# A change to a kernel

A Trainium2 kernel in Tile. Each change is traced through the code before it is run; then its result is given, and at the end why.

## The inputs

From the reference program:

~~~python
kernel_name = 'mk_xattn_ffn_d1_seqx_r4_2a1544'
~~~

The reference program's inputs, by name, type and shape:

~~~text
x: float32 [16, 100, 512]
ctx_2048: float32 [16, 361, 512]
L0_xattn_Wq: float32 [512, 512]
L0_xattn_bq: float32 [512]
L0_xattn_Wkv: float32 [512, 1024]
L0_xattn_bkv: float32 [1024]
L0_xattn_Wp: float32 [512, 512]
L0_xattn_bp: float32 [512]
L0_ffn_w13: float32 [2816, 512]
L0_ffn_w2: float32 [512, 1408]
L0_ffn_norm_w: float32 [1408]
~~~

## The kernel

This version passes the check below. Parts that the changes do not touch are left out, as marked.

~~~python
import math
from contextlib import ExitStack
import concourse.bass as bass
import concourse.tile as tile
from concourse import mybir
from concourse.masks import make_identity
from concourse._compat import with_exitstack
F32 = mybir.dt.float32
F32R = mybir.dt.float32r
F16 = mybir.dt.float16
BF16 = mybir.dt.bfloat16
I8 = mybir.dt.int8
U8 = mybir.dt.uint8
AF = mybir.ActivationFunctionType
ALU = mybir.AluOpType
AX = mybir.AxisListType
PSUM = bass.MemoryType.PSUM
DRAM = bass.MemoryType.DRAM
P = 128
C = 512
H = 16
HD = 32
NQ = 1600
NK = 5776
KB = 126
NB = 46
NKP = NB * KB
NT = 13
G = 4
HID = 1408
NF = 11
LN255 = math.log(255.0)
MAGIC = 12582912.0
LAG = 3
WHEN = {
# ... lines 36 to 40 left out
KEYS = ((1, 3, 5, 7, 9, 11), (13, 15, 17, 19, 21, 23), (25, 27, 29, 31, 33, 35), (37, 39, 41, 43, 45, 48))
CHUNKS = ((1536, 1024, 1536, 1024, 656), (1024, 1536, 1024, 1536, 656))
@with_exitstack
def xattn_ffn(ctx: ExitStack, tc: tile.TileContext, xin, ctxt, wq, bq, wkv, bkv, wp, bp, w13, w2, nw, out):
    nc = tc.nc
    qscale = 1.0 / math.sqrt(HD)
    dram = ctx.enter_context(tc.tile_pool(name="dram", bufs=1, space=DRAM))
    const = ctx.enter_context(tc.tile_pool(name="const", bufs=1))
    o_dram = dram.tile([NQ, 3 * P], F32, name="o_dram")
    x1_dram = dram.tile([NQ, C], F32, name="x1_dram")
    q_dram = dram.tile([C, NT * P], BF16, name="q_dram")
    ident_f = const.tile([P, P], F32, name="ident_f")
    make_identity(nc, ident_f)
    ident_b = const.tile([P, P], BF16, name="ident_b")
    nc.vector.tensor_copy(ident_b, ident_f)
    ones_f = const.tile([P, P], F32, name="ones_f")
    nc.vector.memset(ones_f, 1.0)
    ones_m = const.tile([P, P], F32R, name="ones_m")
    ones_l = const.tile([P, P], F32R, name="ones_l")
    with tc.tile_pool(name="mask", bufs=1) as mask:
        mrow = mask.tile([P, P], F32, name="mrow")
# ... lines 62 to 67 left out
    ones_r = const.tile([2, P], F32R, name="ones_r")
    nc.vector.tensor_copy(ones_r, ones_f[0:2, :])
    neg1 = const.tile([P, 1], F16, name="neg1")
    nc.vector.memset(neg1, -1.0)
    magic = const.tile([P, 1], F32, name="magic")
    nc.vector.memset(magic, MAGIC)
    eps_t = const.tile([P, 1], F32, name="eps_t")
    nc.vector.memset(eps_t, 1e-5)
    def bias_parts(f, dst, p0=0):
        m0, m1 = (ident_f[p0 : p0 + 2, p0 + i : p0 + i + 1] for i in (0, 1))
        nc.vector.tensor_copy(dst, f)
        nc.vector.tensor_tensor(f, f, dst.bitcast(F32), ALU.subtract)
        nc.vector.tensor_scalar(f, f, m1, None, ALU.mult)
        nc.vector.scalar_tensor_tensor(dst, dst.bitcast(F32), m0, f, ALU.mult, ALU.add)
    def split(raw, hi, lo, eng):
        nc.scalar.copy(hi, raw)
        eng.tensor_tensor(lo, raw, hi.bitcast(F32), ALU.subtract)
    sv_all = const.tile([P, 4], F32, name="sv_all")
    og = const.tile([P, NT, 2 * HD], F32, name="og")
    ends = ctx.enter_context(tc.tile_pool(name="ends", bufs=1, side="right"))
    kb1 = ends.tile([P, NB * P // 2], F32, name="kb1")
    gen = ctx.enter_context(ExitStack())
    genp = gen.enter_context(tc.tile_pool(name="genp", bufs=1, side="right"))
    kb0 = genp.tile([P, NB * P // 2], F32, name="kb0")
    vraw = genp.tile([P, NB + 4, P], F32, name="vraw")
    kints = [b.bitcast(BF16).rearrange("p (t c) -> p t c", c=P) for b in (kb0, kb1)]
    early = ctx.enter_context(tc.tile_pool(name="early", bufs=1))
    window = early.ring(38656)
    v8 = window.tile([P, NB, P], I8, name="v8")
    stack = [window.tile([P, 8, 3 * HD], BF16, name=f"stack{i}") for i in range(2)]
    qTs, kTs = [], []
    for i in range(2):
        qTs.append(window.tile([3 * HD, NQ], BF16, name=f"qT{i}"))
        kTs.append(window.tile([3 * HD, NKP], BF16, name=f"kT{i}"))
    att = ctx.enter_context(ExitStack())
    main = att.enter_context(tc.tile_pool(name="main", bufs=1))
    bkv_r = main.tile([P, 2 * P], F32R, name="bkv_r")
    qs = main.tile([P, NT, H], F32, name="qs")
    nqs = main.tile([P, NT, H], F32, name="nqs")
    qsp = main.tile([P, H // 2], F32, name="qsp")
    nqsp = main.tile([P, H // 2], F32, name="nqsp")
    usum = main.tile([P, 2, 50], F32, name="usum")
    ring = att.enter_context(tc.tile_pool(name="ring", bufs=2))
    codes = [main.tile([P, NB, P], F16, name=f"codes{i}") for i in range(2)]
# ... lines 112 to 118 left out
    batch = {}
    fin = {}
    exp_ = {}
    live = False
    def load(g, t):
        if g < H // G and t < NB:
            cbs[g, t] = genp.tile([P, 4, P], F32, name=f"cb_{g}_{t}", tag="cb", bufs=3)
            nc.scalar.dma_start(cbs[g, t], ctxt[:, t])
    def prefetch(g, i):
        if i < 4:
            if i == 0:
                wts_g[g] = genp.tile([P, 4, 2 * P], F32, name=f"wkv_{g}", tag="wkv", bufs=1)
            nc.scalar.dma_start(wts_g[g][:, i, :], wkv[:, g, i, :])
        if i:
            load(g, i - 1)
    def first_max(t):
        if t % 2 == 0:
            batch["am", 0, t // 2] = ring.tile([P, 2, G], F32, name=f"am_0_{t}", tag="am", bufs=3)
        nc.vector.tensor_reduce(
            batch["am", 0, t // 2][:, t % 2, :],
            batch["pp", 0, t][:, P:].rearrange("p (h d) -> p h d", d=HD),
            AX.X,
            ALU.max,
            apply_absolute_value=True,
        )
    def first_keep(t):
        pp = batch.pop(("pp", 0, t))
        k = NB + t % 4
        nc.scalar.copy(vraw[:, t : k + 1 : k - t, :], pp.rearrange("p (two c) -> p two c", two=2))
    def unit_pe(g, t, kb):
        if t == 0 and kb == 0:
            kint[g] = kints[g % 2]
            ks[g] = ring.tile([P, NB, G], F32, name=f"ks_{g}", tag="ks")
        if kb == 0 and t % 2 == 0:
            batch["pp", g] = psa.tile([P, 2, 2 * P], F32, name=f"pp_{g}_{t}", tag="pp")
        pp = batch["pp", g][:, t % 2, :]
        nc.tensor.matmul(pp, cbs[g, t][:, kb, :], wts_g[g][:, kb, :], start=(kb == 0), stop=False)
        if kb == 3:
            nc.tensor.matmul(
# ... lines 158 to 160 left out
                start=False,
                stop=True,
            )
    def pair_max(g, u):
        batch["am", g, u] = ring.tile([P, 2, G], F32, name=f"am_{g}_{u}", tag="am", bufs=3)
        nc.vector.tensor_reduce(
            batch["am", g, u],
            batch["pp", g][:, :, P:].rearrange("p t (h d) -> p t h d", d=HD),
            AX.X,
            ALU.max,
            apply_absolute_value=True,
        )
    def pair_keep(g, u):
        pp = batch.pop(("pp", g))
        k = NB // 2 + u % 2
        nc.scalar.copy(
            vraw.rearrange("p (u t) c -> p u t c", t=2)[:, u : k + 1 : k - u],
            pp.rearrange("p t (two c) -> p two t c", two=2),
        )
    def keys_scale(g, u):
        (nc.gpsimd if live else nc.vector).tensor_scalar(
            ks[g][:, 2 * u : 2 * u + 2, :], batch.pop(("am", g, u)), 1.0 / 127.0, 1e-8, ALU.mult, ALU.max
        )
    def keys_inverse(g, u):
        batch["rs", g, u] = ring.tile([P, 2, G], F32, name=f"rs_{g}_{u}", tag="rs", bufs=3)
        nc.vector.reciprocal(batch["rs", g, u], ks[g][:, 2 * u : 2 * u + 2, :])
    def keys_round(g, u):
        k = NB + (2 * u) % 4
        kv = vraw[:, k : k + 2, :].rearrange("p t (h d) -> p (t h) d", d=HD)
        nc.gpsimd.tensor_tensor(
            kv,
            kv,
            batch.pop(("rs", g, u)).rearrange("p t h -> p (t h)").unsqueeze(2).broadcast_to([P, 2 * G, HD]),
            ALU.mult,
        )
        mb = magic.unsqueeze(1).broadcast_to([P, 2, P])
        nc.gpsimd.tensor_tensor(vraw[:, k : k + 2, :], vraw[:, k : k + 2, :], mb, ALU.add)
        nc.gpsimd.tensor_tensor(kint[g][:, 2 * u : 2 * u + 2, :], vraw[:, k : k + 2, :], mb, ALU.subtract)
    def values_max(g, t0):
        t1 = min(t0 + (4 if live else 8), NB)
        if t0 == 0:
            fin["vm"] = genp.tile([P, P], F32, name=f"vm_{g}", tag="vm", bufs=1)
        vm = fin["vm"] if t0 == 0 else genp.tile([P, P], F32, name=f"vp_{g}_{t0}", tag="vp", bufs=1)
        nc.vector.tensor_reduce(
            vm, vraw[:, t0:t1, :].rearrange("p t c -> p c t"), AX.X, ALU.max, apply_absolute_value=True
        )
        if t0:
            nc.vector.tensor_tensor(fin["vm"], fin["vm"], vm, ALU.max)
    def values_turn(g, pool):
        fin["pt"] = pool.tile([P, P], F32, name=f"vmt_{g}", tag="tr")
        nc.tensor.transpose(fin["pt"], fin["vm"], ident_f)
    def values_scale(g):
        vmx = genp.tile([P, 1], F32, name=f"vmx_{g}", tag="vmx", bufs=1)
        nc.vector.reduce_max(vmx, fin["pt"], axis=AX.X)
        nc.vector.tensor_scalar(sv_all[:, g : g + 1], vmx, 1.0 / 127.0, 1e-8, ALU.mult, ALU.max)
        fin["rsv"] = genp.tile([P, 1], F32, name=f"rsv_{g}", tag="rsv", bufs=1)
        nc.vector.reciprocal(fin["rsv"], sv_all[:, g : g + 1])
    def values_diag(g):
        fin["diag"] = genp.tile([P, P], F32, name=f"diag_{g}", tag="vm", bufs=1)
        nc.gpsimd.tensor_scalar(fin["diag"], ident_f, fin["rsv"], None, ALU.mult)
    def values_spread(g, pool):
        fin["pb"] = pool.tile([P, P], F32, name=f"rsvb_{g}", tag="tr")
        nc.tensor.matmul(fin["pb"], ones_f, fin["diag"], start=True, stop=True)
    def values_keep(g):
        fin["rsvb"] = genp.tile([P, P], F32, name=f"rsvs_{g}", tag="vp", bufs=1)
        nc.scalar.copy(fin["rsvb"], fin["pb"])
    def values_divide(g, t0, t1, c0=0, c1=P):
        v = vraw[:, t0:t1, c0:c1]
        by = fin["rsvb"][:, c0:c1].unsqueeze(1).broadcast_to([P, t1 - t0, c1 - c0])
        (nc.gpsimd if live else nc.vector).tensor_tensor(v, v, by, ALU.mult)
    def values_round(g, t0, t1, c0=0, c1=P):
        nc.scalar.copy(v8[:, t0:t1, c0:c1], vraw[:, t0:t1, c0:c1])
    def next_stack():
        exp_["n"] = exp_.get("n", 0) + 1
        return stack[exp_["n"] % 2]
    def keys_split(h, c0, parts=(0, 1, 2)):
        g, hh = divmod(h, G)
        n = min(8, NB - c0)
        if 0 in parts:
            if c0 == 0:
                kT[h] = kTs[h % 2]
            exp_["st", h, c0] = next_stack()
            exp_["kd", h, c0] = ring.tile([P, 8, HD], F32, name=f"kd_{h}_{c0}", tag="kd", bufs=1)
            ki = kint[g][:, c0 : c0 + n, hh * HD : (hh + 1) * HD]
            sc_ = ks[g][:, c0 : c0 + n, hh : hh + 1].broadcast_to([P, n, HD])
        kd = exp_["kd", h, c0][:, :n, :]
        st = [exp_["st", h, c0][:, :n, i * HD : (i + 1) * HD] for i in range(3)]
        if 0 in parts:
            nc.gpsimd.tensor_tensor(kd, ki, sc_, ALU.mult)
            nc.gpsimd.tensor_tensor(st[0], ki, sc_, ALU.mult)
        if 1 in parts:
            nc.gpsimd.tensor_tensor(st[1], kd, st[0], ALU.subtract)
            nc.gpsimd.tensor_tensor(kd, kd, st[0], ALU.subtract)
        if 2 in parts:
            nc.gpsimd.tensor_tensor(st[2], kd, st[1], ALU.subtract)
    def keys_turn(h, c0, pool):
        n = min(8, NB - c0)
        st = exp_.pop(("st", h, c0))
        pt = exp_["pt", h, c0] = pool.tile([3 * HD, 8, P], BF16, name=f"kt_{h}_{c0}", tag="tr")
        for b in range(n):
            nc.tensor.transpose(pt[:, b, :], st[:, b, :], ident_b)
    def keys_keep(h, c0):
        n = min(8, NB - c0)
        nc.scalar.copy(
            kT[h][:, c0 * KB : (c0 + n) * KB].rearrange("p (b k) -> p b k", k=KB), exp_.pop(("pt", h, c0))[:, :n, 2:]
        )
    def query_load(h, c0=0, c1=NQ):
        qT[h] = qTs[h % 2]
        for r in range(3):
            nc.scalar.dma_start(qT[h][r * HD : (r + 1) * HD, c0:c1], q_dram[h * HD : (h + 1) * HD, c0:c1])
    def values_copy(h, i):
        hh = h % G
        if i == 0:
            v16[h] = ring.tile([P, NB, HD], F16, name=f"v16_{h}", tag="v16")
        b0, b1 = (0, NB // 2) if i == 0 else (NB // 2, NB)
        nc.gpsimd.tensor_copy(v16[h][:, b0:b1, :], v8[:, b0:b1, hh * HD : (hh + 1) * HD])
    def values_sum(h, pool):
        ps = exp_["vs", h] = pool.tile([NB, HD], F32, name=f"vs_{h}", tag="tr")
        for d in range(HD):
            nc.tensor.matmul(ps[:, d : d + 1], v16[h][:, :, d], neg1, start=True, stop=True)
    def values_sum_keep(h):
        ps = exp_.pop(("vs", h))
        exp_["s32", h] = ring.tile([NB, HD], F32, name=f"s32_{h}", tag="s32", bufs=1)
        exp_["row0", h] = ring.tile([NB, HD], F16, name=f"row0_{h}", tag="row0", bufs=1)
        nc.scalar.copy(exp_["s32", h], ps)
        nc.scalar.copy(exp_["row0", h], exp_["s32", h])
        nc.scalar.dma_start(v16[h][0:1, :, :], exp_["row0", h])
    def values_rest(h):
        r = exp_["row1", h] = ring.tile([NB, HD], F16, name=f"row1_{h}", tag="row1", bufs=1)
        nc.gpsimd.tensor_tensor(r, exp_.pop(("s32", h)), exp_.pop(("row0", h)), ALU.subtract)
    def values_rest_keep(h):
        nc.scalar.dma_start(v16[h][1:2, :, :], exp_.pop(("row1", h)))
    CH = (480, 480, 448)
    order = [(c, i, kb) for c in range(3) for i in (0, 1) for kb in range(4)]
    def slot(k):
        if k < 11:
            return k % 6 if k < 8 else k - 5
        return 6 + ((k - 11) % 6 if k < 23 else (k - 23) % 5)
    def staging(k, w):
        i = slot(k)
        if i < 6:
            return kb1[:, i * CH[0] : i * CH[0] + w]
        i -= 6
        if i < 3:
            return last["wp"][:, i, :w]
        return (last["x"], last["x3"], last["gq"])[i - 3][:, :w]
    def piece_load(k, eng=nc.scalar):
        if k < 24:
            c, i, kb = order[k]
            c0 = i * HID + sum(CH[:c])
            eng.dma_start(staging(k, CH[c]), w13[:, kb, c0 : c0 + CH[c]])
        else:
            eng.dma_start(staging(k, C), w2[:, k - 24, :])
    def piece_high(k):
        c, i, kb = order[k] if k < 24 else (3, 0, k - 24)
        nc.scalar.copy(last_w[c][0][:, i * 4 + kb, :], staging(k, (*CH, C)[c]))
    def piece_low(k, eng=nc.gpsimd):
        c, i, kb = order[k] if k < 24 else (3, 0, k - 24)
        hi, lo = (m[:, i * 4 + kb, :] for m in last_w[c])
        eng.tensor_tensor(lo, staging(k, (*CH, C)[c]), hi.bitcast(F32), ALU.subtract)
# ... lines 321 to 323 left out
    with (
        tc.tile_pool(name="pro", bufs=2) as pro,
        tc.tile_pool(name="pps", bufs=1, space=PSUM) as pps,
        tc.manual_schedule(),
    ):
        wkh = pro.tile([P, 4, 2 * P], F32R, name="wkh", bufs=1)
        wkl = pro.tile([P, 4, 2 * P], F32R, name="wkl", bufs=1)
        wqh = pro.tile([P, 4, C], F32R, name="wqh", bufs=1)
        wql = pro.tile([P, 4, C], F32R, name="wql", bufs=1)
        bkv_f = pro.tile([P, 2 * P], F32, name="bkv_f", bufs=1)
        bq_r = pro.tile([2, C], F32R, name="bq_r", bufs=1)
        parts = {}
        pairs = {}
        def staged(name, src, rows=P):
            raw = parts[name] = pro.tile([P, C], F32, name=name, tag="raw", bufs=6)
            nc.sync.dma_start(raw[0:rows], src)
        def context(t):
            if t < NB:
                staged(f"cr_{t}", ctxt[:, t].rearrange("p k c -> p (k c)"))
        def context_high(t):
            raw = parts[f"cr_{t}"].rearrange("p (k c) -> p k c", c=P)
            parts["h", t] = pro.tile([P, 4, P], F32R, name=f"ch_{t}", tag="ch", bufs=3)
            nc.scalar.copy(parts["h", t], raw)
        def context_low(t):
            raw = parts.pop(f"cr_{t}").rearrange("p (k c) -> p k c", c=P)
            lo = parts["l", t] = pro.tile([P, 4, P], F32R, name=f"cl_{t}", tag="cl", bufs=3)
            (nc.vector if t % 3 else nc.gpsimd).tensor_tensor(lo, raw, parts["h", t].bitcast(F32), ALU.subtract)
        def first_unit(t):
            hi, lo = parts.pop(("h", t)), parts.pop(("l", t))
            pp = batch["pp", 0, t] = pps.tile([P, 2 * P], F32, name=f"pp_0_{t}", tag="pp", bufs=4)
            for kb in range(4):
                for a, b in ((hi, wkh), (hi, wkl), (lo, wkh)):
                    nc.tensor.matmul(pp, a[:, kb, :], b[:, kb, :], start=(kb == 0 and b is wkh and a is hi), stop=False)
            nc.tensor.matmul(pp, (ones_l if t == NB - 1 else ones_m)[0:2, :], bkv_r[0:2, :], start=False, stop=True)
        def norm_load(t):
            xn = pairs["xn", t] = pro.tile([P, C], F32, name=f"xn_{t}", tag="xn", bufs=3)
            if t < NT - 1:
                nc.scalar.dma_start(xn, xin[t * P : (t + 1) * P, :])
            else:
                nc.scalar.dma_start(xn[0:64, :], xin[t * P : NQ, :])
                nc.scalar.dma_start(xn[64:P, :], xin[t * P : NQ, :])
        def norm_stats(t):
            st = pro.tile([P, 6], F32, name=f"st_{t}", tag="st")
            mv = pairs["mv", t] = pro.tile([P, 2], F32, name=f"mv_{t}", tag="mv")
            nc.vector.bn_stats(st, pairs["xn", t])
            nc.vector.bn_aggr(mv, st)
        def norm_root(t):
            sd = pairs["sd", t] = pro.tile([P, 1], F32, name=f"sd_{t}", tag="sd")
            nc.scalar.activation(sd, pairs["mv", t][:, 1:2], AF.Sqrt, bias=eps_t)
        def norm_apply(t):
            mv, sd = pairs.pop(("mv", t)), pairs.pop(("sd", t))
            nc.vector.reciprocal(sd, sd)
            xn = pairs["xn", t]
            nc.vector.tensor_scalar(xn, xn, mv[:, 0:1], sd, ALU.subtract, ALU.mult)
        def query_transpose(t):
            pt = pps.tile([P, 4, P], F32, name=f"xnt_{t}", tag="xnt")
            xn = pairs.pop(("xn", t))
            for kb in range(4):
                nc.tensor.transpose(pt[:, kb, :], xn[:, kb * P : (kb + 1) * P], ident_f)
            pairs["xT", t] = pt
        def query_move(t):
            pt = pairs.pop(("xT", t))
            xh = pairs["xh", t] = pro.tile([P, 4, P], F32R, name=f"xh_{t}", tag="xh")
            xl = pairs["xl", t] = pro.tile([P, 4, P], F32R, name=f"xl_{t}", tag="xl")
            nc.scalar.copy(xh, pt)
            nc.vector.tensor_tensor(xl, pt, xh.bitcast(F32), ALU.subtract)
        def query_project(t):
            xh, xl = pairs.pop(("xh", t)), pairs.pop(("xl", t))
            pq = pairs["pq", t] = pps.tile([P, C], F32, name=f"pq_{t}", tag="pq", bufs=2)
            for kb in range(4):
                for a, b in ((xh, wqh), (xh, wql), (xl, wqh)):
                    nc.tensor.matmul(pq, a[:, kb, :], b[:, kb, :], start=(kb == 0 and b is wqh and a is xh), stop=False)
            nc.tensor.matmul(pq, ones_r, bq_r, start=False, stop=True)
        def query_codes(t):
            pq = pairs.pop(("pq", t)).rearrange("p (h d) -> p h d", d=HD)
            am = pro.tile([P, H], F32, name=f"qam_{t}", tag="qam")
            nc.vector.tensor_reduce(am, pq, AX.X, ALU.max, apply_absolute_value=True)
            nc.vector.tensor_scalar(qs[:, t, :], am, qscale / 127.0, 1e-8, ALU.mult, ALU.max)
            nc.vector.tensor_scalar(nqs[:, t, :], qs[:, t, :], -1.0, None, ALU.mult)
            rq = pro.tile([P, H], F32, name=f"rq_{t}", tag="rq", bufs=1)
            nc.vector.reciprocal(rq, qs[:, t, :])
            nc.vector.tensor_scalar(rq, rq, qscale, None, ALU.mult)
            qi = pairs["qi", t] = pro.tile([P, C], I8, name=f"qi_{t}", tag="qi", bufs=1)
            nc.vector.tensor_tensor(
                qi.rearrange("p (h d) -> p h d", d=HD), pq, rq.unsqueeze(2).broadcast_to([P, H, HD]), ALU.mult
            )
        def query_store(t):
            q16 = pro.tile([P, C], BF16, name=f"q16_{t}", tag="q16", bufs=1)
            nc.scalar.copy(q16, pairs.pop(("qi", t)))
            q16T = pro.tile([P, 4, P], BF16, name=f"q16T_{t}", tag="q16T")
            nc.sync.dma_start_transpose(q16T, q16)
            nc.sync.dma_start(q_dram[:, t * P : (t + 1) * P].rearrange("(g c) t -> c g t", c=P), q16T)
        jobs = []
        def at(when, fn, *args):
            jobs.append((when, len(jobs), fn, args))
        for i in (0, 1):
            staged(f"wk_{i}", wkv[:, 0, 2 * i : 2 * i + 2, :].rearrange("p k c -> p (k c)"))
        for g in range(4):
            nc.scalar.dma_start(
                bkv_f[32 * g : 32 * g + 2, :], bkv[:, g * 2 * P : (g + 1) * 2 * P].broadcast_to([2, 2 * P])
            )
        kint[0] = kints[0]
        ks[0] = ring.tile([P, NB, G], F32, name="ks_0", tag="ks")
        def halve_weights(name, hi, lo, eng):
            raw = parts.pop(name)
            split(raw.rearrange("p (k c) -> p k c", c=hi.shape[-1]) if len(hi.shape) > 2 else raw, hi, lo, eng)
        for i in (0, 1):
            k = slice(2 * i, 2 * i + 2)
            at(-2.5, halve_weights, f"wk_{i}", wkh[:, k, :], wkl[:, k, :], nc.vector)
        for g in range(4):
            k = slice(32 * g, 32 * g + 2)
            at(-0.5 if g == 0 else 4 + g, bias_parts, bkv_f[k, :], bkv_r[k, :], 32 * g)
        for i in range(4):
            at(i + 0.5, staged, f"wq_{i}", wq[:, i, :])
            at(i + 2.5, halve_weights, f"wq_{i}", wqh[:, i, :], wql[:, i, :], nc.gpsimd)
        at(5.5, staged, "bq", bq.broadcast_to([2, C]), 2)
        at(8.0, lambda: bias_parts(parts.pop("bq")[0:2], bq_r))
        for t in range(NB):
            at(max(t + WHEN["context"], -3.0), context, t)
            at(max(t + WHEN["high"], -2.0), context_high, t)
            at(max(t + WHEN["low"], -2.0), context_low, t)
            at(t, first_unit, t)
            at(t + WHEN["max"], first_max, t)
            at(t + WHEN["keep"], first_keep, t)
            if t % 2:
                u = t // 2
                at(t + WHEN["scale"], keys_scale, 0, u)
                at(t + WHEN["inverse"], keys_inverse, 0, u)
                at(t + WHEN["round"], keys_round, 0, u)
            if t % 8 == 7 or t == NB - 1:
                c0 = t // 8 * 8
                at(t + WHEN["values"], values_max, 0, c0)
                for i in range(3):
                    at(t + WHEN["split"] + (i if t < NB - 1 else 0.5 * i), keys_split, 0, c0, (i,))
                at(t + WHEN["turn" if t < NB - 1 else "last"], keys_turn, 0, c0, pps)
                at(t + WHEN["turn" if t < NB - 1 else "last"], keys_keep, 0, c0)
        for t in range(NT):
            n = WHEN["first"] + WHEN["every"] * t
            for name, fn in (
                ("load", norm_load),
                ("stats", norm_stats),
                ("root", norm_root),
                ("apply", norm_apply),
                ("move", query_move),
                ("project", query_project),
                ("codes", query_codes),
                ("store", query_store),
            ):
                at(max(n + WHEN[name], -2.0), fn, t)
            at(n, query_transpose, t)
        n = WHEN["first"] + WHEN["every"] * 7 + WHEN["store"] + 4
        at(n, query_load, 0, 0, 8 * P)
        for i in range(2):
            at(20 + 10 * i, nc.gpsimd.memset, codes[i], 1024.0)
        n = NB + WHEN["finish"] - 1
        at(n, values_turn, 0, pps)
        at(n, values_scale, 0)
        at(n, values_diag, 0)
        at(n + WHEN["spread"], values_spread, 0, pps)
        at(n + WHEN["spread"], values_keep, 0)
        for i in range(4):
            at(n + WHEN["divide"] + 0.3 * i, values_divide, 0, NB * i // 4, NB * (i + 1) // 4)
            at(n + WHEN["divide"] + 0.3 * i + 0.1, values_round, 0, NB * i // 4, NB * (i + 1) // 4)
        at(n + WHEN["copy"], values_copy, 0, 0)
        at(n + WHEN["copy"] + 0.6, values_copy, 0, 1)
        for i in range(4):
            at(NB - 5 + i, prefetch, 1, i)
# ... lines 491 to 495 left out
        nc.vector.tensor_scalar(nqsp, qsp, -1.0, None, ALU.mult)
    live = True
    late = att.enter_context(tc.tile_pool(name="late", bufs=1, reuse_waits="tile"))
    score = [late.tile([P, NKP], F32, name=f"score{i}") for i in range(2)]
    for s in score:
        nc.gpsimd.memset(s[:, NK:], -1e30)
    small = att.enter_context(tc.tile_pool(name="small", bufs=4))
    psa = ctx.enter_context(tc.tile_pool(name="psa", bufs=1, space=PSUM, reuse_waits="tile"))
    scores_ps = att.enter_context(ExitStack())
    sps = scores_ps.enter_context(tc.tile_pool(name="sps", bufs=1, space=PSUM, reuse_waits="tile"))
    with tc.manual_schedule():
# ... lines 507 to 510 left out
        NTI = len(tiles)
        plan = [{"pool": [], "turn": [], "pe": [], "dve": [], "act0": [], "act": []} for _ in range(NTI + 8)]
        def put(n, where, fn, *args, first=False):
            plan[n][where].insert(0 if first else len(plan[n][where]), lambda: fn(*args))
        def plan_keys(h, n, c0):
            put(n, "pool", keys_split, h, c0)
            put(n + 1, "turn", keys_turn, h, c0, psa)
            put(n + 1, "act0", keys_keep, h, c0)
        def plan_values(h, n0, n1):
            put(n0, "pool", values_copy, h, 0)
            put(n1, "pool", values_copy, h, 1)
            put(n1 + 1, "turn", values_sum, h, psa)
            put(n1 + 1, "act0", values_sum_keep, h)
            put(n1 + 2, "pool", values_rest, h)
            put(n1 + 2, "act", values_rest_keep, h)
        def plan_pair(g, u, n):
            for t in (0, 1):
                for kb in range(4):
                    put(n + t, "pe", unit_pe, g, 2 * u + t, kb)
                put(n + t, "act", load, g, 2 * u + t + 3)
            put(n + 1, "dve", pair_max, g, u)
            put(n + 1, "act", pair_keep, g, u, first=True)
            put(n + 2, "pool", keys_scale, g, u)
            put(n + 2, "dve", keys_inverse, g, u)
            put(n + (4 if 12 < n % 50 < 35 else 3), "pool", keys_round, g, u)
        def open_last():
            gen.close()
            pool = ctx.enter_context(tc.tile_pool(name="last", bufs=1, side="right", reuse_waits="tile"))
            last["bp"] = pool.tile([1, C], F32, name="bp_s")
            nc.scalar.dma_start(last["bp"], bp)
            last["wp"] = pool.tile([P, 4, C], F32, name="wp_s")
            last["x"] = pool.tile([P, C], F32, name="x_s")
            last["o"] = pool.tile([P, 3 * P], F32, name="o_s")
            last["oT"] = pool.tile([P, 3, P], F32, name="oT_s")
            last["og"] = pool.tile([P, NT, 2 * HD], F32, name="og7")
            last_w[0] = [pool.tile([P, 8, CH[0]], F32R, name=f"w13{p}_0") for p in "hl"]
        def weight_load(kb):
            nc.scalar.dma_start(last["wp"][:, kb, :], wp[:, kb, :])
        def weight_scale(kb):
            w = last["wp"][:, kb, :]
            nc.gpsimd.tensor_scalar(w, w, sv_all[:, kb : kb + 1], None, ALU.mult)
        def part_load(j, o):
            r = height[j]
            nc.scalar.dma_start(last["o" if o else "x"][:r], (o_dram if o else xin)[j * P : j * P + r, :])
        def part_turn(j):
            r = height[j]
            pt = last["pt"] = psa.tile([P, 4, P], F32, name=f"pot_{j}", tag="pp")
            for kb in range(3):
                nc.tensor.transpose(pt[:, kb, :r], last["o"][:r, kb * P : (kb + 1) * P], ident_f[:r, :r])
        def part_keep(j):
            r = height[j]
            nc.scalar.copy(last["oT"][:, :, :r], last.pop("pt")[:, 0:3, :r])
        def part_project(j, i, kb):
            r = height[j]
            if i == 0 and kb == 0:
                last["po"] = psa.tile([P, C], F32, name=f"ppo_{j}", tag="pp")
            c = slice(i * 2 * P, (i + 1) * 2 * P)
            a, b = (last["oT"][:, kb, :r], last["wp"][:, kb, c]) if kb < 3 else (ones_f[0:1, :r], last["bp"][:, c])
            nc.tensor.matmul(last["po"][:r, c], a, b, start=(kb == 0), stop=(kb == 3))
        def part_add(j):
            r = height[j]
            nc.vector.tensor_tensor(last["x"][:r], last.pop("po")[:r], last["x"][:r], ALU.add)
        def part_store(j):
            r = height[j]
            nc.scalar.dma_start(x1_dram[j * P : j * P + r, :], last["x"][:r])
        def keep_busy(first, tag="pp"):
            if first:
                batch["busy"] = psa.tile([P, 2 * P], F32, name="busy", tag=tag)
            nc.tensor.matmul(batch["busy"], ident_f, last["wp"][:, 3, 0 : 2 * P], start=True, stop=True)
        def keep_warm(h):
            busy = psa.tile([P, C], F32, name="warm", tag="pp")
            for _ in range(2):
                nc.tensor.matmul(busy, ident_b[0 : 3 * HD, :], kT[h][:, 0:C], start=True, stop=True)
        T = {}
        tail_ps = []
        def open_tail():
            T["nw"] = window.tile([P, HID], F32, name="nw_b")
            T["x1s"] = [window.tile([P, C], F32, name=f"x1_{i}") for i in range(4)]
            T["hTs"] = [window.tile([P, 4, P], F32R, name=f"hT_{i}") for i in range(3)]
            T["xn"] = window.tile([P, C], F32, name="xn2")
            T["rl"] = [window.tile([P, CH[0]], F32, name=f"rl_{i}") for i in range(2)]
            T["inv1"] = window.tile([P, NT], F32, name="inv1")
            T["tiny"] = window.tile([P, 2, 24], F32, name="tiny")
            T["rw"] = [window.tile([P, CH[0]], F32, name=f"rw_{i}") for i in range(2)]
            T["gq"] = window.tile([P, HID], BF16, name="gq")
            T["gT"] = window.tile([P, NF, P], F32R, name="gT")
# ... lines 597 to 599 left out
        def norm_weights():
            nc.scalar.dma_start(T["nw"], nw.broadcast_to([P, HID]))
        def tiny(t, r, i, n=1):
            return T["tiny"][:r, t % 2, i : i + n]
        def turn_ps(name, dtype, shape):
            T["turn"] = T.get("turn", 0) + 1
            if tail_ps and T["turn"] % 2:
                return tail_ps[0].tile(shape, dtype, name=name, tag="t4")
            return psa.tile(shape, dtype, name=name, tag="tr")
        def a_load(t):
            r = height[t]
            T["x1", t] = T["x1s"][t % 4]
            (nc.scalar if t < 2 else nc.sync).dma_start(T["x1", t][:r], x1_dram[t * P : t * P + r, :])
        def a_turn(t):
            r = height[t]
            pt = turn_ps(f"ott_{t}", F32, [P, P])
            for i, o in enumerate((og, last["og"])):
                if t < NT - 1:
                    nc.tensor.matmul(pt[64 * i : 64 * i + 64, :], o[:, t, :], ident_f, start=True, stop=True)
                else:
                    for j in (0, 1):
                        q = slice(j * 64, j * 64 + 64)
                        p0 = 64 * i + HD * j
                        nc.tensor.matmul(pt[p0 : p0 + HD, :r], o[q, t, 0:HD], ident_f[q, q], start=True, stop=True)
            nc.scalar.copy(last["oT"][:, t % 3, :r], pt[:, :r])
        def a_project(t):
            r = height[t]
            po = T["po", t] = psa.tile([P, C], F32, name=f"po_{t}", tag="pp")
            nc.tensor.matmul(po[:r], last["oT"][:, t % 3, :r], last["wp"][:, 3, :], start=True, stop=True)
        def a_norm(t):
            r = height[t]
            x1 = T["x1", t]
            nc.vector.tensor_tensor(x1[:r], T.pop(("po", t))[:r], x1[:r], ALU.add)
            mv = tiny(t, r, 6, 2)
            nc.vector.bn_stats(tiny(t, r, 0, 6), x1[:r])
            nc.vector.bn_aggr(mv, tiny(t, r, 0, 6))
        def a_codes(t):
            r = height[t]
            x1, xn, inv1 = T["x1", t], T["xn"], T["inv1"]
            mean, var, sd, top, am = (tiny(t, r, i) for i in (6, 7, 8, 9, 20))
            nc.vector.tensor_scalar(xn[:r], x1[:r], mean, None, ALU.subtract)
            nc.vector.tensor_reduce(top, xn[:r], AX.X, ALU.max, apply_absolute_value=True)
            nc.vector.tensor_scalar(am, top, 1e-5 * math.sqrt(1e-5), 1.0 / 127.0, ALU.max, ALU.mult)
            nc.vector.reciprocal(am, am)
            nc.vector.tensor_scalar(xn[:r], xn[:r], am, MAGIC, ALU.mult, ALU.add)
            nc.vector.tensor_scalar(T["hq"][:r], xn[:r], MAGIC, None, ALU.subtract)
            nc.scalar.activation(sd, var, AF.Sqrt, bias=eps_t[:r])
        def a_scale(t):
            r = height[t]
            sd, top = tiny(t, r, 8), tiny(t, r, 9)
            i1 = T["inv1"][:r, t : t + 1]
            nc.vector.reciprocal(sd, sd)
            nc.vector.tensor_scalar(i1, top, sd, 1e-5, ALU.mult, ALU.max)
            nc.vector.tensor_scalar(i1, i1, 1.0 / 127.0, None, ALU.mult)
        def a_keep(t):
            r = height[t]
            ph = turn_ps(f"ph_{t}", BF16, [P, 4, P])
            for kb in range(4):
                nc.tensor.transpose(ph[:, kb, :r], T["hq"][:r, kb * P : (kb + 1) * P], ident_b[:r, :r])
            hT = T["h", t] = T["hTs"][t % 3]
            if t > 1:
                nc.scalar.copy(hT[:, :, :r], ph[:, :, :r])
            else:
                nc.vector.tensor_copy(hT, ph)
        def b_up(t, c):
# ... lines 665 to 667 left out
            p1 = tail_ps[0].tile([P, 512], F32, name=f"p1_{t}_{c}", tag="p1", bufs=2)
            p3 = tail_ps[0].tile([P, 512], F32, name=f"p3_{t}_{c}", tag="p3", bufs=2)
# ... lines 670 to 685 left out
        def b_gate(t, c):
            r = height[t]
            w = CH[c]
            c0 = sum(CH[:c])
            g = T["g"][t % 2][:r, c0 : c0 + w]
            p3, rl, rw = T.pop(("c", t, c))
            i1 = T["inv1"][:r, t : t + 1]
            nc.vector.scalar_tensor_tensor(rl[:r, :w], p3[:r, :w], i1, rl[:r, :w], ALU.mult, ALU.mult)
            nc.scalar.activation(rl[:r, :w], rl[:r, :w], AF.Square, accum_out=tiny(t, r, 10 + c))
            nc.vector.scalar_tensor_tensor(g, p3[:r, :w], i1, rw[:r, :w], ALU.mult, ALU.mult)
            nc.vector.tensor_reduce(tiny(t, r, 13 + c), g, AX.X, ALU.max, apply_absolute_value=True)
# ... lines 697 to 711 left out
        def b_turn(t):
            r = height[t]
            gq, gT = T["gq"], T["gT"]
            for f0 in range(0, NF, 4):
                n = min(4, NF - f0)
                pg = turn_ps(f"pg_{t}_{f0}", BF16, [P, 4, P])
                for i in range(n):
                    nc.tensor.transpose(pg[:, i, :r], gq[:r, (f0 + i) * P : (f0 + i + 1) * P], ident_b[:r, :r])
                nc.scalar.copy(gT[:, f0 : f0 + n, :r], pg[:, :n, :r])
        def b_down(t):
            r = height[t]
            gT = T["gT"]
            py = T["py", t] = psa.tile([P, C], F32, name=f"py_{t}", tag="oacc")
            for f in range(NF):
                for p in (0, 1):
                    nc.tensor.matmul(
                        py[:r], gT[:, f, :r], last_w[3][p][:, f, :], start=(f == 0 and p == 0), stop=(f == NF - 1 and p == 1)
                    )
        def b_out(t):
            r = height[t]
            py, x1 = T.pop(("py", t)), T.pop(("x1", t))
            nc.vector.scalar_tensor_tensor(x1[:r], py[:r], tiny(t, r, 19), x1[:r], ALU.mult, ALU.add)
            nc.sync.dma_start(out[t * P : t * P + r, :], x1[:r])
        for g in range(H // G):
            base = g * 50
            h = g * G
            for hx, starts in zip(range(h + 1, min(h + 5, H)), KEYS):
                for i in range(6):
                    plan_keys(hx, base + starts[i], 8 * i)
            if g == 0:
                put(2, "act", query_load, h, 8 * P, NQ)
                put(1, "turn", values_sum, h, psa)
                put(1, "act0", values_sum_keep, h)
                put(2, "pool", values_rest, h, first=True)
                put(2, "act0", values_rest_keep, h)
            for hx, n0, n1, n2 in ((h + 1, 5, 4, 8), (h + 2, 18, 18, 20), (h + 3, 30, 30, 32), (h + 4, 43, 50, 50)):
                if hx < H:
                    put(base + n0, "act", query_load, hx)
                    plan_values(hx, base + n1, base + n2)
            if g + 1 == H // G:
                for kb in range(4):
                    put(base + 4, "act", weight_load, kb)
                    put(base + 6, "pool", weight_scale, kb)
                for j in range(NT):
                    n = base + 6 + 3 * j
                    put(n - 1, "act", part_load, j, True)
                    put(n + 1, "turn", part_turn, j)
                    put(n + 1, "act0", part_keep, j)
                    put(n + 1, "act", part_load, j, False)
                    for kb in range(4):
                        put(n + 2, "pe", part_project, j, 0, kb)
                        put(n + 3, "pe", part_project, j, 1, kb)
                    if len(plan[n + 1]["turn"]) == 1:
                        for kb in range(4):
                            put(n + 1, "pe", keep_busy, kb == 0, "tr")
                    put(n + 3, "dve", part_add, j)
                    put(n + 4, "act0", part_store, j)
                for k in range(8):
                    n = base + (38 + k // 2 if k < 6 else 42)
                    put(n, "act", piece_load, k)
                    put(n + 2, "act", piece_high, k)
                    put(n + 3, "pool", piece_low, k)
                for k in range(8, 15):
                    put(base + 41 + k // 2, "act", piece_load, k)
                put(base + 46, "act", open_tail)
                for n in range(base + 45, base + 50):
                    for kb in range(3 if n == base + 49 else 4):
                        put(n, "pe", keep_busy, kb == 0)
                put(base + 47, "act", norm_weights)
                put(base + 46, "act", a_load, 0)
                put(base + 46, "act", a_load, 1)
                put(base + 48, "act", piece_load, 15)
                put(base + 48, "turn", a_turn, 0)
                put(base + 49, "pe", a_project, 0)
                put(base + 49, "turn", a_turn, 1)
                break
            for u in range(NB // 2):
                plan_pair(g + 1, u, base + 2 * u)
            x = base + NB - 1
            for n in range(x + 1, base + 50):
                for _ in range(4):
                    put(n, "pe", keep_warm, h + 3)
            for i in range(12):
                put(base + (42 if i == 9 else min(NB, 4 * i + 4)), "dve", values_max, g + 1, 4 * i)
            put(x + 2, "turn", values_turn, g + 1, psa)
            put(x + 2, "dve", values_scale, g + 1)
            put(x + 3, "pool", values_diag, g + 1, first=True)
            put(x + 3, "turn", values_spread, g + 1, psa)
            put(x + 3, "act0", values_keep, g + 1)
            put(x + 4, "pool", values_divide, g + 1, 0, NB, 0, HD)
            put(x + 4, "act", values_round, g + 1, 0, NB, 0, HD)
            for i in range(12):
                n = x + (6 + (i - 1) // (2 if g + 2 < H // G else 4) if i else 4)
                put(n, "pool", values_divide, g + 1, 4 * i, min(4 * i + 4, NB), HD, P)
                put(n, "act", values_round, g + 1, 4 * i, min(4 * i + 4, NB), HD, P)
            if g + 2 < H // G:
                for i in range(4):
                    put(x + 1 + i, "act", prefetch, g + 2, i)
        rTs = {}
        oacc = {}
        WINDOWS = (
            ((0, 0, 0), (1, 1, 8), (0, 1, 8), (0, 1, 16), (0, 1, 14)),
            ((0, 0, 0), (1, 0, 8), (0, 2, 8), (0, 1, 16), (0, 1, 14)),
        )
        def av(n, a, b):
            h, t = tiles[n]
            if t < NT - 1:
                if t == 0 and a == 0:
                    oacc[h] = psa.tile([P, NT, HD], F32, name=f"oacc_{h}", tag="oacc")
                for bl in range(a, b):
                    nc.tensor.matmul(
                        oacc[h][:, t, :],
                        rTs[n, bl // 23][:, bl % 23, :],
                        v16[h][:, bl, :],
# ... lines 826 to 828 left out
            else:
                for i in (0, 1):
                    for bl in range(a, b):
                        nc.tensor.matmul(
                            oacc[h][i * 64 : (i + 1) * 64, t, :],
                            rTs[n, bl // 23][:, bl % 23, i * 64 : (i + 1) * 64],
                            v16[h + i][:, bl, :],
                            start=(bl == 0),
                            stop=(bl == NB - 1),
                        )
            if b == NB and (t == NT - 1 or (t == NT - 2 and h % 2 == 1)):
                evacuate(h, n, 0 if h < H - 1 else 10)
            elif b == NB and h == H - 1 and t in (5, 9):
                evacuate(h, n, 0 if t == 5 else 6)
        def evacuate(h, n, t0):
            i = h % 2
            to = og if h < H - 2 else last["og"]
            n1 = n % 50 + 1
            t1 = tiles[n][1] + 1
            k = t1 - t0
            ru = small.tile([P, 13], F32, name=f"ru_{h}_{t0}", tag="ru")
            nc.vector.tensor_tensor(ru[:, :k], usum[:, 0, n1 - k : n1], usum[:, 1, n1 - k : n1], ALU.add)
            nc.vector.reciprocal(ru[:, :k], ru[:, :k])
            m = min(k, 12)
            nc.vector.tensor_tensor(
                to[:, t0 : t0 + m, i * HD : (i + 1) * HD],
                oacc[h][:, t0 : t0 + m, :],
                ru[:, 0:m].unsqueeze(2).broadcast_to([P, m, HD]),
                ALU.mult,
            )
            if i == 0:
                nc.vector.tensor_scalar(to[:, 12, 0:HD], oacc[h][:, 12, :], ru[:, 12:13], None, ALU.mult)
            elif h < H - 4:
                leave.append((h - 1, og))
        def store(h, og):
            c0 = h * HD
            nc.sync.dma_start(
                o_dram[0 : 12 * P, c0 : c0 + 2 * HD].rearrange("(t p) c -> p t c", p=P), og[:, 0:12, :]
            )
            for j in (0, 1):
                nc.sync.dma_start(
                    o_dram[12 * P : NQ, c0 + j * HD : c0 + (j + 1) * HD], og[j * 64 : (j + 1) * 64, 12, 0:HD]
                )
        def exponentials(which, i):
            n, sc, cd, nb, s1 = which
            b0 = i * NB // 2
            b1 = b0 + NB // 2
            nc.scalar.activation(
                cd[:, b0:b1, :].bitcast(U8).rearrange("p b (k two) -> p b k two", two=2)[:, :, 2:, 0],
                sc[:, b0 * KB : b1 * KB].rearrange("p (b k) -> p b k", k=KB),
                AF.Exp,
                bias=nb,
                scale=s1,
                accum_out=usum[:, i, n % 50 : n % 50 + 1],
            )
            r = late.tile([P, NB // 2, P], F16, name=f"rT_{n}_{i}", tag="rT", bufs=4)
            rTs[n, i] = r
            nc.sync.dma_start_transpose(r, cd[:, b0:b1, :].rearrange("p b k -> p (b k)"))
        pend = None
        leave = []
        ready = []
        for n in range(NTI):
            todo = plan[n]
            if n == NTI - 46:
                open_last()
            for fn in todo["pool"]:
                fn()
            h, t = tiles[n]
            sc = score[n % 2]
            cd = codes[n % 2]
            mx = small.tile([P, 5], F32, name=f"mx_{n}", tag="mx")
            col = 0
            quarters = list(todo["pe"])
            for c in range(5):
                w = CHUNKS[n % 2][c]
                which = (n + c) % 2
                sl = sps.tile([P, 1024 if which else 1536], F32, name=f"sl_{n}_{c}", tag=f"sl{which}")
                for x0 in range(0, w, 512):
                    x1 = min(w, x0 + 512)
                    if t < NT - 1:
                        nc.tensor.matmul(
                            sl[:, x0:x1],
                            qT[h][:, t * P : (t + 1) * P],
                            kT[h][:, col + x0 : col + x1],
                            start=True,
                            stop=True,
                        )
                    else:
                        for i in (0, 1):
                            nc.tensor.matmul(
                                sl[i * 64 : (i + 1) * 64, x0:x1],
                                qT[h + i][:, t * P : NQ],
                                kT[h + i][:, col + x0 : col + x1],
                                start=True,
                                stop=True,
                            )
                nc.vector.tensor_scalar(
                    sc[:, col : col + w], sl[:, :w], 1.0, None, ALU.mult, ALU.max, accum_out=mx[:, c : c + 1]
                )
                col += w
                turn, units, blocks = WINDOWS[n % 2][c]
                if turn:
                    for fn in todo["turn"]:
                        fn()
                    for fn in todo["act0"]:
                        fn()
                    if pend is not None:
                        exponentials(pend, 1)
                        pend = None
                    while leave:
                        store(*leave.pop())
                for _ in range(units):
                    if quarters:
                        quarters.pop(0)()
                if c == 0 and n >= LAG:
                    ready.append((n - LAG, 0))
                while blocks and ready:
                    m, b0 = ready.pop(0)
                    b1 = min(NB, b0 + blocks)
                    av(m, b0, b1)
                    blocks -= b1 - b0
                    if b1 < NB:
                        ready.insert(0, (m, b1))
                if c == 3:
                    m1 = small.tile([P, 1], F32, name=f"m1_{n}", tag="m1")
                    nc.gpsimd.tensor_scalar(m1, mx[:, 0:1], mx[:, 1:2], mx[:, 2:3], ALU.max, ALU.max)
            for fn in todo["dve"]:
                fn()
            for fn in todo["act"]:
# ... lines 958 to 960 left out
            m2 = small.tile([P, 1], F32, name=f"m2_{n}", tag="m2")
            nb = small.tile([P, 1], F32, name=f"nb_{n}", tag="nb")
            nc.gpsimd.tensor_scalar(m2, mx[:, 3:4], mx[:, 4:5], m1, ALU.max, ALU.max)
            nc.gpsimd.tensor_scalar(nb, m2, s2, LN255, ALU.mult, ALU.add)
            pend = (n, sc, cd, nb, s1)
            exponentials(pend, 0)
        def parts(k0, k1):
            for k in range(k0, k1):
                piece_high(k)
                piece_low(k, nc.vector if k % 2 else nc.gpsimd)
                for after in range(k + 1, 35):
                    if k >= 11 and slot(after) == slot(k):
                        piece_load(after, nc.sync)
                        break
        scores_ps.close()
        tail_ps.append(ctx.enter_context(tc.tile_pool(name="tps", bufs=1, space=PSUM, reuse_waits="tile")))
# ... lines 977 to 996 left out
        wts = ctx.enter_context(tc.tile_pool(name="wts", bufs=1, reuse_waits="tile"))
        last_w[3] = [wts.tile([P, NF, C], F32R, name=f"w2{p}") for p in "hl"]
        for c in (1, 2):
            last_w[c] = [wts.tile([P, 8, CH[c]], F32R, name=f"w13{p}_{c}") for p in "hl"]
# ... lines 1001 to 1078 left out
_INS = [
# ... lines 1080 to 1108 left out
def kernel(**inputs):
# ... lines 1110 to 1113 left out
    for i, a in enumerate(_layout(inputs)):
        arrays[f"in_{i}"] = a
        args.append(nc.dram_tensor(f"in_{i}", a.shape, mybir.dt.from_np(a.dtype), kind="ExternalInput").ap())
    args.append(nc.dram_tensor("out_0", (NQ, C), F32, kind="ExternalOutput").ap())
# ... lines 1118 to 1122 left out
~~~

## The check

Each version is built for the chip and then run in the instruction-level simulator with its race detector on. The run must end, and the outputs must be finite and agree with the reference within bounds. A version can fail by a data race, a semaphore race, a deadlock, NaN or inf, wrong values, a read of memory that it has not written, or a refusal by the build. The simulator fills memory that was never written with NaN and refuses most reads of bytes that still belong to an earlier tile. Tile gives a tile its slot at its first write; tiles of one tag take their slots in the order in which the code first writes them, while other ready work may be reordered; a deadlock over slots is found when the kernel is built.

## Change 1, to the kernel above

~~~diff
--- before.py
+++ after.py
@@ -196,13 +196,12 @@
         mb = magic.unsqueeze(1).broadcast_to([P, 2, P])
         nc.gpsimd.tensor_tensor(vraw[:, k : k + 2, :], vraw[:, k : k + 2, :], mb, ALU.add)
         nc.gpsimd.tensor_tensor(kint[g][:, 2 * u : 2 * u + 2, :], vraw[:, k : k + 2, :], mb, ALU.subtract)
-    def values_max(g, t0):
-        t1 = min(t0 + (4 if live else 8), NB)
-        if t0 == 0:
+    def values_max(g, t0, t1, c0=0, c1=P):
+        if t0 == 0 and c0 == 0:
             fin["vm"] = genp.tile([P, P], F32, name=f"vm_{g}", tag="vm", bufs=1)
-        vm = fin["vm"] if t0 == 0 else genp.tile([P, P], F32, name=f"vp_{g}_{t0}", tag="vp", bufs=1)
+        vm = fin["vm"][:, c0:c1] if t0 == 0 else genp.tile([P, P], F32, name=f"vp_{g}_{t0}", tag="vp", bufs=1)
         nc.vector.tensor_reduce(
-            vm, vraw[:, t0:t1, :].rearrange("p t c -> p c t"), AX.X, ALU.max, apply_absolute_value=True
+            vm, vraw[:, t0:t1, c0:c1].rearrange("p t c -> p c t"), AX.X, ALU.max, apply_absolute_value=True
         )
         if t0:
             nc.vector.tensor_tensor(fin["vm"], fin["vm"], vm, ALU.max)
@@ -452,7 +451,7 @@
                 at(t + WHEN["round"], keys_round, 0, u)
             if t % 8 == 7 or t == NB - 1:
                 c0 = t // 8 * 8
-                at(t + WHEN["values"], values_max, 0, c0)
+                at(t + WHEN["values"], values_max, 0, c0, t + 1)
                 for i in range(3):
                     at(t + WHEN["split"] + (i if t < NB - 1 else 0.5 * i), keys_split, 0, c0, (i,))
                 at(t + WHEN["turn" if t < NB - 1 else "last"], keys_turn, 0, c0, pps)
@@ -791,8 +790,10 @@
             for n in range(x + 1, base + 50):
                 for _ in range(4):
                     put(n, "pe", keep_warm, h + 3)
-            for i in range(12):
-                put(base + (42 if i == 9 else min(NB, 4 * i + 4)), "dve", values_max, g + 1, 4 * i)
+            for i in range(8):
+                put(base + 30 + 12 * i // 7, "dve", values_max, g + 1, 0, 30, 16 * i, 16 * i + 16)
+            put(base + 43, "dve", values_max, g + 1, 30, 38)
+            put(base + 46, "dve", values_max, g + 1, 38, NB)
             put(x + 2, "turn", values_turn, g + 1, psa)
             put(x + 2, "dve", values_scale, g + 1)
             put(x + 3, "pool", values_diag, g + 1, first=True)
@@ -846,20 +847,29 @@
             n1 = n % 50 + 1
             t1 = tiles[n][1] + 1
             k = t1 - t0
+            c = slice(i * HD, (i + 1) * HD)
             ru = small.tile([P, 13], F32, name=f"ru_{h}_{t0}", tag="ru")
-            nc.vector.tensor_tensor(ru[:, :k], usum[:, 0, n1 - k : n1], usum[:, 1, n1 - k : n1], ALU.add)
+            late = h >= H - 4
+            (nc.vector if late else nc.gpsimd).tensor_tensor(
+                ru[:, :k], usum[:, 0, n1 - k : n1], usum[:, 1, n1 - k : n1], ALU.add
+            )
             nc.vector.reciprocal(ru[:, :k], ru[:, :k])
+            if not late:
+                nc.scalar.copy(to[:, t0:t1, c], oacc[h][:, t0:t1, :])
+                by = ru[:, :k].unsqueeze(2).broadcast_to([P, k, HD])
+                put(n + LAG + 1, "pool", nc.gpsimd.tensor_tensor, to[:, t0:t1, c], to[:, t0:t1, c], by, ALU.mult)
+                if i:
+                    put(n + LAG + 3, "turn", store, h - 1, to)
+                return
             m = min(k, 12)
             nc.vector.tensor_tensor(
-                to[:, t0 : t0 + m, i * HD : (i + 1) * HD],
+                to[:, t0 : t0 + m, c],
                 oacc[h][:, t0 : t0 + m, :],
                 ru[:, 0:m].unsqueeze(2).broadcast_to([P, m, HD]),
                 ALU.mult,
             )
             if i == 0:
                 nc.vector.tensor_scalar(to[:, 12, 0:HD], oacc[h][:, 12, :], ru[:, 12:13], None, ALU.mult)
-            elif h < H - 4:
-                leave.append((h - 1, og))
         def store(h, og):
             c0 = h * HD
             nc.sync.dma_start(
@@ -885,7 +895,6 @@
             rTs[n, i] = r
             nc.sync.dma_start_transpose(r, cd[:, b0:b1, :].rearrange("p b k -> p (b k)"))
         pend = None
-        leave = []
         ready = []
         for n in range(NTI):
             todo = plan[n]
@@ -935,8 +944,6 @@
                     if pend is not None:
                         exponentials(pend, 1)
                         pend = None
-                    while leave:
-                        store(*leave.pop())
                 for _ in range(units):
                     if quarters:
                         quarters.pop(0)()
~~~

### Trace

1. Hunks in the diff's order.
 - `values_max` takes explicit `t1`, `c0`, `c1`. It touches `fin["vm"]` (tag "vm", bufs=1), tag "vp" (bufs=1) and `vraw`.
 - The prologue call passes `t + 1` as `t1`.
 - The main plan replaces twelve row chunks by eight column strips over rows 0 to 30 and two row chunks, 30 to 38 and 38 to 46.
 - `evacuate` gains `c` and `late`. For heads below 12, the add of `usum` goes to gpsimd, the PSUM read to scalar, the multiply to gpsimd one iteration later, and the store into a later "turn" list. `leave` goes away in three places.

2. Prologue trips. At t=7, c0=0 and t1=8; at t=15, 8 and 16; at t=45, c0=40 and t1=46. The old rule `min(t0 + 8, NB)` gave the same bounds. With `c0=0, c1=P` the slice `fin["vm"][:, 0:128]` is the whole tile. Equal to before.

3. Do the strips cover every column before use? The index `base + 30 + 12 * i // 7` gives offsets 30, 31, 33, 35, 36, 38, 40, 42, with columns 0-16, 16-32, up to 112-128. The tile is created only where `t0 == 0 and c0 == 0`, which is the first strip, at 30. The later strips find the same `fin["vm"]`. The input `vraw[:, 0:30, c0:c1]`, rearranged, is [128, 16, 30] and the output is [128, 16]. The first read of the full tile is the `tensor_tensor` max at 43, after the last strip at 42, so no unwritten column is left.

4. Are the rows there? `pair_keep` for pair u runs in "act" of base+2u+1. Rows 28 and 29 are u=14, at base+29, before the strip at 30. Rows 36 and 37 are u=18, at base+37, before 43. Rows 44 and 45 are u=22, at base+45, before 46. Then `values_turn` is at x+2 = base+47 in "turn", and the "dve" entry at 46 precedes it. Every row 0 to 45 enters the max once. The producers come first in the trace, so Tile's semaphores cover ACT to DVE.

5. Can the single slots lock? Tag "vm" held `diag` of the previous group, last read by `values_spread` at x+3 = base-2 of this group; the new tile is written at base+30. Tag "vp" held `rsvs`, whose last reader is `values_divide` at x_prev+6+(10//2) = x_prev+11 = base+6; the first new "vp" is at 43. The second "vp", at 46, follows the last read of the first at 43. `rsvs` of this group follows at x+3. All the releases lie earlier in the order.

6. Could the next group's rows overwrite `vraw` before a strip reads it? The strips read by base+42, while the next writes to rows 0 and 1 come at base+51. In-place division starts at x+4 = base+49, after 46. Closed.

7. Now `evacuate`. Which iteration calls it? `ready.append((n - LAG, 0))` happens at c=0. The windows give blocks 8, 8, 16, 14 = 46, so b1 reaches 46 at c=4 of iteration m+3, with m passed as n. `put(n + LAG + 1, "pool", ...)` is then list m+4, not yet started; `put(n + LAG + 3, "turn", ...)` is list m+6. No list is appended to while or after it is walked. `plan` has NTI+8 lists and m is at most about 149 here. Each lambda binds its own `fn, args` from the call of `put`, so nothing is bound late.

8. Names. `late = h >= H - 4` is local to `evacuate`, and the pool `late` is used in `exponentials`, another function. `c` is local too. Does a reader of `leave` remain? The printed uses are all removed; lines 958 to 960 and 977 to 996 are left out and cannot be checked.

9. Values. `tiles` is left out, but `n % 50` and k = 13 or 12 imply that the even head's tiles 0 to 12 come before the odd head's 0 to 11. For h even, t0=0, t1=13, k=13: the copy moves `oacc[h][:, 0:13, :]` into `og` columns 0:32, column t=12 included, which the old `tensor_scalar` handled. For h odd, k=12, columns 32:64. `ru[:, :k]` broadcast over 32 gives [128, k, 32], matching both. Index check: n=12 reads usum 0:13; n=24 reads 13:25; n=149 gives n1=50 and 38:50. Same product as before.

10. Legality. The Trainium skill's PSUM page bars GpSimd from PSUM. The gpsimd operands are `usum`, `ru` and `to`, all in SBUF; the only PSUM read is `nc.scalar.copy(to[:, t0:t1, c], oacc[h][:, t0:t1, :])`, fp32 on ScalarE, which may read it. The stride-0 operand on gpsimd has the form that `keys_round` uses.

11. Could the copy meet a PE write in the same bank? `oacc` is allocated as [128, 13, 32] fp32, 1664 bytes, one bank. The next head's first matmul comes in iteration m+4 at c=1 on a new tile of the tag, so it must wait for the release that depends on the copy. Does that wait close a cycle? The copy needs PE work up to iteration m+3 and the earlier accesses to `og`, and ACT reaches it after earlier work. Every wait points back in the code's order.

12. Ordering of `ru`: gpsimd add, vector reciprocal, gpsimd multiply, each a tracked dependency through one tile. Four bufs, with evacuations twelve or more iterations apart, keep the slot. The `usum` columns are rewritten fifty tiles later.

13. `og` reuse. For pair p the even copy is at 15+25p, its multiply at 16+25p, the odd copy at 27+25p, its multiply at 28+25p, the store at 30+25p, and the next even copy at 40+25p. The store reads both halves after both multiplies. For heads 12 and 13 the vector writes `og` from iteration 165, after the last store at 155.

14. The tightest place: does a load of `o_dram` precede the last store? For h=11, m=149, the store sits in plan[155]["turn"]. The first `part_load(0, True)` is at base+6-1 = 155, "act". Within an iteration "turn" runs at c=1 and "act" after all five c, so the store is traced first and the load becomes a read after write on a Tile tensor with a semaphore. One list later and the load would have read unwritten DRAM; here the order holds. Removing `while leave` took away no other wait. The test `len(plan[n + 1]["turn"]) == 1` runs before the loop, so the dynamic entries do not alter it.

15. Space: no tile is added or grown.

16. Weighing: no fault found. The riskiest access is the `o_dram` load at iteration 155, closed by "turn" at c=1 preceding `for fn in todo["act"]:`. The residue is the unseen lines around `tiles` and `leave`. The forecast is that the version passes.

Verdict before the run: it passes the check (chance of passing: 89 in 100).

### Result

The version passed the check.

## Why change 1 passed

A near version read memory that it had not written, or went out of bounds:

~~~text
RuntimeError: Attempt to read data for sbuf tensor vm_1_5326 (id: 672) accessed memory that's potentially conflicting with
  - diag_0_2038 (line 218, id: 382)
~~~

From that version to this one:

~~~diff
--- before.py
+++ after.py
@@ -792,5 +792,5 @@
                     put(n, "pe", keep_warm, h + 3)
             for i in range(8):
-                put(base + 30 + 2 * i, "dve", values_max, g + 1, 0, 30, 16 * i, 16 * i + 16)
+                put(base + 30 + 12 * i // 7, "dve", values_max, g + 1, 0, 30, 16 * i, 16 * i + 16)
             put(base + 43, "dve", values_max, g + 1, 30, 38)
             put(base + 46, "dve", values_max, g + 1, 38, NB)
@@ -858,7 +858,7 @@
                 nc.scalar.copy(to[:, t0:t1, c], oacc[h][:, t0:t1, :])
                 by = ru[:, :k].unsqueeze(2).broadcast_to([P, k, HD])
-                put(n + 1, "pool", nc.gpsimd.tensor_tensor, to[:, t0:t1, c], to[:, t0:t1, c], by, ALU.mult)
+                put(n + LAG + 1, "pool", nc.gpsimd.tensor_tensor, to[:, t0:t1, c], to[:, t0:t1, c], by, ALU.mult)
                 if i:
-                    put(n + 3, "turn", store, h - 1, to)
+                    put(n + LAG + 3, "turn", store, h - 1, to)
                 return
             m = min(k, 12)
~~~

The easiest place to break is the order of the column strips against the first row chunk. Only the first strip makes `fin["vm"]`, and each strip writes 16 of its 128 columns. The call `values_max, g + 1, 30, 38`, at base+43, is the first to read the whole tile, through `nc.vector.tensor_tensor(fin["vm"], fin["vm"], vm, ALU.max)`. All eight strips must be issued before it.

The line that keeps this right is `put(base + 30 + 12 * i // 7, ...)`: the offsets are 30, 31, 33, 35, 36, 38, 40 and 42, so columns 112 to 128 are written one iteration before the read.

The near version used `base + 30 + 2 * i`, whose last offset is 44. The max at 43 then read columns 112 to 128 of `vm_1` unwritten. Tag "vm" has `bufs=1`, and its earlier tile was `diag_0`, which is the pair the message names. The second hunk mends a separate fault that the message does not name: `evacuate` runs in iteration n+3 at c=4, so the "pool" list of n+1 and the "turn" list of n+3 had already been walked, and the multiply and the store put there would never have been issued.

The rule comes from the check as stated: most reads of bytes that still belong to an earlier tile are refused. A slot given at a partial first write does not make the other columns written.

The early rows are also safe: rows 28 and 29 are kept at base+29, before the first strip.

On a chip. No chip run of this version is shown, and a pass in the simulator leaves that open.

The trace in hindsight. The forecast was right. Step 3 decided it: it listed the eight offsets and placed the last strip, at 42, before the full read at 43, which is exactly where the near version failed. Step 16 named the `o_dram` load as the riskiest access, and this pass agrees with step 14's order.

Step 12 is false in "evacuations twelve or more iterations apart". Head 15 also evacuates at `t in (5, 9)` and then at t=11, so gaps of 4 and 2 occur. The gaps are 12 and 13 for the heads that take the new path, so its conclusion holds there.

Steps 8 and 9 rested on left-out lines (`leave`, `tiles`); the pass shows that no leftover use of `leave` broke the run.

To carry over. When one full write of a tile is split into strips spread over a schedule, compute every strip's position and check that the last one precedes the first read of the whole tile.
